# A change to a kernel

A Trainium2 kernel in raw Bass. Each change is traced through the code before it is run; then its result is given, and at the end why.

## The inputs

From the reference program:

~~~python
kernel_name = 'mk_dlrm_tower_d1_rec_r8_8940a3'
~~~

The reference program's inputs, by name, type and shape:

~~~text
r_dense_features: float32 [512, 128]
ids: int32 [512, 26]
tbl_0: float32 [12500, 128]
tbl_1: float32 [12500, 128]
tbl_2: float32 [1250, 128]
tbl_3: float32 [1250, 128]
tbl_4: float32 [125000, 128]
tbl_5: float32 [12500, 128]
tbl_6: float32 [1000, 128]
tbl_7: float32 [1250, 128]
tbl_8: float32 [1000, 128]
tbl_9: float32 [12500, 128]
tbl_10: float32 [1250, 128]
tbl_11: float32 [1000, 128]
tbl_12: float32 [1250, 128]
tbl_13: float32 [1000, 128]
tbl_14: float32 [1000, 128]
tbl_15: float32 [12500, 128]
tbl_16: float32 [12500, 128]
tbl_17: float32 [1000, 128]
tbl_18: float32 [1000, 128]
tbl_19: float32 [12500, 128]
tbl_20: float32 [1000, 128]
tbl_21: float32 [1250, 128]
tbl_22: float32 [1250, 128]
tbl_23: float32 [12500, 128]
tbl_24: float32 [1250, 128]
tbl_25: float32 [1000, 128]
W_top1: float32 [607, 512]
b_top1: float32 [512]
W_top2: float32 [512, 256]
b_top2: float32 [256]
W_top3: float32 [256, 1]
~~~

## The kernel

This version passes the check below.

~~~python
import concourse.bass as bass
from concourse import mybir
from concourse.alu_op_type import AluOpType
from contextlib import ExitStack
fp32 = mybir.dt.float32
fp32r = mybir.dt.float32r
i32 = mybir.dt.int32
ACT = mybir.ActivationFunctionType
BATCH, D, FIELDS = 512, 128, 26
NV = FIELDS + 1
TB = 128
TILES = BATCH // TB
N1, N2 = 512, 256
C1 = N1 // 128
QUADS, Q = 4, 32
SLOTS = NV - 1
ZC = -(-SLOTS // QUADS)
ZHALF = (ZC + 1) // 2
BIAS_ROW = Q * (SLOTS - QUADS * (ZC - 1))
GRP = 4
FOUR = Q * (QUADS - 1) + NV
VPAD = Q
SHARE = 125
PICKED_FIRST, PICKED_LATER = [8, 17, 18, 20], [11, 13, 14, 25]
PICKED = PICKED_FIRST + PICKED_LATER
NP, NF = len(PICKED), len(PICKED_FIRST)
ACT_LOTS = [0, 2, 2, 2, 1, 1, 1, 2]
BATCH_K = 8
GRAMS = TB // QUADS // BATCH_K
WARM_UP = 24
def runs(vectors):
    out = []
    for v in vectors:
        r = out[-1] if out else []
        if r and len(r) < GRP and (len(r) == 1 or v - r[-1] == r[1] - r[0]):
            r.append(v)
        else:
            out.append([v])
    return out
def span(run):
    return slice(run[0], run[-1] + 1, run[1] - run[0] if len(run) > 1 else 1)
GROUPS = [runs([v for v in range(1, NV) if v - 1 not in fields]) for fields in (PICKED_FIRST, PICKED)]
NG = len(GROUPS[0])
assert len(GROUPS[1]) == NG
EVEN, ODD = len(range(0, NG, 2)), len(range(1, NG, 2))
WHOLE = [0] + [f + 1 for f in PICKED]
WHOLE_RUNS = runs(WHOLE[:1 + NF]) + runs(WHOLE[1 + NF:])
FIRST_RUNS = len(runs(WHOLE[:1 + NF]))
AFTER_PRODUCTS, IN_LAYER1, AFTER_LAYER1 = range(0, 2), range(2, 4), range(4, NG)
BEFORE = 6
FIRST_TURNS = [[], [0], [1], [2, 3], [4], [5]]
RING = 28
def groups(t):
    return GROUPS[min(t, 1)]
SEQUENCE = [(t, g, v) for t in range(TILES) for g, group in enumerate(groups(t)) for v in group]
TURN_OF = {(t, v): n for n, (t, g, v) in enumerate(SEQUENCE)}
def place(t, v):
    return TURN_OF[t, v] % RING
def last_turn(t, v):
    n = TURN_OF[t, v] - RING
    return SEQUENCE[n][0] * NG + SEQUENCE[n][1] + 1 if n >= 0 else 0
def samples(m):
    return slice(0 if m < NF else TB, BATCH)
def pair_row(i):
    return D + i * (NV - 1) - i * (i - 1) // 2
def chunk_rows(c):
    return BIAS_ROW + 1 if c == ZC - 1 else 128
W1_PIECES = [range(c, min(c + 2, ZC)) for c in range(0, ZC, 2)]
def piece_of(i):
    return i // QUADS // len(W1_PIECES[0])
def slots_of(n):
    return range(QUADS * W1_PIECES[n][0], min(QUADS * (W1_PIECES[n][-1] + 1), SLOTS))
def dlrm_tower(nc, dense, ids, ids_by_field, tables, w1, b1, w2, b2, w3, out):
    LOTS = tables[PICKED[0]].shape[0] // SHARE
    DVE_LOTS = [LOTS - n for n in ACT_LOTS]
    for f in PICKED:
        assert LOTS * SHARE == tables[f].shape[0]
    with ExitStack() as ctx:
        def sb(name, shape, dt=fp32):
            return ctx.enter_context(nc.sbuf_tensor(name, shape, dt))
        def pb(name, shape):
            return ctx.enter_context(nc.psum_tensor(name, shape, fp32))
        def sem(name):
            return ctx.enter_context(nc.semaphore(name))
        idx = sb("idx", [TB, TILES, FIELDS], i32)
        idb = sb("idb", [128, 2, BATCH], i32)
        rowid = sb("rowid", [128, LOTS])
        minus_rowid = sb("minus_rowid", [128, LOTS])
        distance = sb("distance", [SHARE, max(ACT_LOTS), BATCH])
        raw = sb("raw", [SHARE, 2, LOTS, D])
        hi = sb("hi", [SHARE, 2, LOTS, D], fp32r)
        lo = sb("lo", [SHARE, 2, LOTS, D], fp32r)
        onehot = sb("onehot", [SHARE, 2, LOTS, BATCH], fp32r)
        whole = sb("whole", [D, 1 + NP, BATCH])
        drows = sb("drows", [TB, TILES, D])
        rows = sb("rows", [TB, RING, D])
        vecT = sb("vecT", [D, Q, QUADS, VPAD])
        dhi = sb("dhi", [D, TB], fp32r)
        dlo = sb("dlo", [D, TB], fp32r)
        pairs = sb("pairs", [128, ZC, TB])
        phi = sb("phi", [128, ZC, TB], fp32r)
        plo = sb("plo", [128, ZC, TB], fp32r)
        ident = sb("ident", [128, 128])
        w1d = sb("w1d", [D, 2, N1])
        wdhi = sb("wdhi", [D, N1], fp32r)
        wdlo = sb("wdlo", [D, N1], fp32r)
        w1z = sb("w1z", [128, ZC, N1])
        wzhi = sb("wzhi", [128, ZC, N1], fp32r)
        wzlo = sb("wzlo", [128, ZC, N1], fp32r)
        w2s = sb("w2s", [128, C1, N2])
        b2s = sb("b2s", [128, N2])
        w3s = sb("w3s", [128, N2])
        h1 = sb("h1", [TB, C1, 128])
        h1T = sb("h1T", [128, C1, TB])
        h2 = sb("h2", [TB, N2])
        weighted = sb("weighted", [TB, N2])
        y = sb("y", [TB, TILES])
        turned = [pb(f"turned{k}", [128, GRP, TB]) for k in range(2)]
        gram = [pb(f"gram{k}", [128, BATCH_K, 128]) for k in range(2)]
        picked_acc = [gram[k][:, 0:GRP, :].rearrange("p a b -> p (a b)") for k in range(2)]
        h1p = pb("h1p", [TB, N1])
        h1Tp = pb("h1Tp", [128, C1, TB])
        h2p = h1Tp[:, 0:N2 // TB, :].rearrange("p a b -> p (a b)")
        def flat(bank):
            return bank[:, 0:C1 // 2, :].rearrange("p a b -> p (a b)")
        last_h1p = [h1p[:, 0:N1 // 2], flat(gram[0])]
        last_h1Tp = [h1Tp[:, 0:C1 // 2, :], gram[1][:, 0:C1 // 2, :]]
        last_h2p = flat(turned[0])
        ids_in = sem("ids_in")
        idb_in = [sem(f"idb_in{k}") for k in range(2)]
        table_in = [sem(f"table_in{k}") for k in range(2)]
        dense_in = sem("dense_in")
        zeros_dve = sem("zeros_dve")
        zeros_act = sem("zeros_act")
        w1z_in = [sem(f"w1z_in{n}") for n in range(len(W1_PIECES))]
        w1d_in = sem("w1d_in")
        small_in = sem("small_in")
        gathered = [[sem(f"gathered{k}_{g}") for g in range(NG)] for k in range(2)]
        ident_zero = sem("ident_zero")
        ident_ready = sem("ident_ready")
        rowid_ready = sem("rowid_ready")
        pads_zero = sem("pads_zero")
        ones_ready = sem("ones_ready")
        w1d_added = sem("w1d_added")
        w1_hi = sem("w1_hi")
        w1_lo = sem("w1_lo")
        minus_ready = sem("minus_ready")
        distance_ready = sem("distance_ready")
        hi_ready = sem("hi_ready")
        lo_ready = sem("lo_ready")
        marked_dve = sem("marked_dve")
        marked_act = sem("marked_act")
        picked = sem("picked")
        dense_turned = sem("dense_turned")
        dense_kept = sem("dense_kept")
        kept = sem("kept")
        turn_done = sem("turn_done")
        vec_dve = sem("vec_dve")
        vec_act = sem("vec_act")
        spread = sem("spread")
        dhi_ready = sem("dhi_ready")
        dlo_ready = sem("dlo_ready")
        gram_done = sem("gram_done")
        pairs_dve = sem("pairs_dve")
        pairs_act = sem("pairs_act")
        phi_ready = sem("phi_ready")
        plo_ready = sem("plo_ready")
        h1_done = sem("h1_done")
        h1_ready = sem("h1_ready")
        h1T_done = sem("h1T_done")
        h1T_ready = sem("h1T_ready")
        h2_done = sem("h2_done")
        h2_ready = sem("h2_ready")
        y_ready = sem("y_ready")
        stored = sem("stored")
        block = ctx.enter_context(nc.Block())
        def parts(c):
            return slice(c[0], c[-1] + 1)
        @block.sync
        def _(sp):
            def load_table(m):
                f, k = PICKED[m], m % 2
                if m >= 2:
                    sp.wait_ge(lo_ready, m - 1)
                src = tables[f].rearrange("(p c) d -> p c d", c=LOTS)
                cut = SHARE - SHARE % 15
                for a, b in ((0, cut), (cut, SHARE)):
                    sp.dma_start(raw[a:b, k, :, :], src[a:b, :, :]).then_inc(table_in[k], 16)
            def load_ids(m):
                if m >= 2:
                    sp.wait_ge(marked_dve, sum(DVE_LOTS[:m - 1]))
                    if sum(ACT_LOTS[:m - 1]):
                        sp.wait_ge(marked_act, sum(ACT_LOTS[:m - 1]))
                f = PICKED[m]
                sp.dma_start(idb[:, m % 2, :],
                             ids_by_field[f:f + 1, :].to_broadcast([128, BATCH])).then_inc(idb_in[m % 2], 16)
            def load_w1z(a, b):
                for i in range(a, b):
                    p = Q * (i % QUADS)
                    sp.dma_start(w1z[p + i + 1:p + NV, i // QUADS, :],
                                 w1[pair_row(i):pair_row(i) + NV - 1 - i, :]).then_inc(w1z_in[piece_of(i)], 16)
            sp.dma_start(idx[:, :, :], ids.rearrange("(t p) f -> p t f", p=TB)).then_inc(ids_in, 16)
            load_ids(0)
            load_table(0)
            load_ids(1)
            load_table(1)
            sp.dma_start(drows[:, :, :], dense.rearrange("(t p) d -> p t d", p=TB)).then_inc(dense_in, 16)
            sp.wait_ge(zeros_dve, 1)
            sp.wait_ge(zeros_act, 1)
            load_w1z(0, 8)
            load_ids(2)
            load_table(2)
            load_w1z(8, 12)
            load_ids(3)
            load_table(3)
            sp.dma_start(w1d[:, 0, :], w1[0:D, :]).then_inc(w1d_in, 16)
            sp.dma_start(w1d[:, 1, :], w1[w1.shape[0] - D:, :]).then_inc(w1d_in, 16)
            load_w1z(12, 16)
            load_ids(4)
            load_table(4)
            load_w1z(16, 20)
            load_ids(5)
            load_table(5)
            load_w1z(20, SLOTS)
            sp.dma_start(w1z[BIAS_ROW:BIAS_ROW + 1, ZC - 1, :], b1).then_inc(w1z_in[-1], 16)
            for m in range(6, NP):
                load_ids(m)
                load_table(m)
            sp.dma_start(w2s[:, :, :], w2.rearrange("(c p) n -> p c n", p=128)).then_inc(small_in, 16)
            sp.dma_start(b2s[:, :], b2.to_broadcast([128, N2])).then_inc(small_in, 16)
            sp.dma_start(w3s[:, :], w3.to_broadcast([128, N2])).then_inc(small_in, 16)
            sp.wait_ge(y_ready, TILES)
            sp.dma_start(out, y[:, :]).then_inc(stored, 16)
            sp.wait_ge(stored, 16)
        @block.gpsimd
        def _(pool):
            nc.gpsimd.iota(rowid[:, :], pattern=[[1, LOTS]], base=0, channel_multiplier=LOTS,
                           allow_small_or_imprecise_dtypes=True).then_inc(rowid_ready, 1)
            nc.gpsimd.memset(ident[:, :], 0.0).then_inc(ident_zero, 1)
            pool.wait_ge(ident_zero, 1)
            nc.gpsimd.affine_select(out=ident[:, :], in_=ident[:, :], compare_op=AluOpType.not_equal, fill=1.0,
                                    base=0, pattern=[[-1, 128]], channel_multiplier=1).then_inc(ident_ready, 1)
            pool.wait_ge(ids_in, 16)
            for t in range(TILES):
                for g, group in enumerate(groups(t)):
                    for v in group:
                        if last_turn(t, v):
                            pool.wait_ge(turn_done, last_turn(t, v))
                        pool.indirect_dma_start(rows[:, place(t, v), :], None, tables[v - 1][:, :],
                                                bass.IndirectOffsetOnAxis(ap=idx[:, t, v - 1:v], axis=0)
                                                ).then_inc(gathered[t % 2][g], 16)
        @block.tensor
        def _(pe):
            def pick(m):
                k = m % 2
                if m >= 2:
                    pe.wait_ge(kept, m - 1)
                pe.wait_ge(hi_ready, m + 1)
                b = samples(m)
                for c in range(LOTS):
                    if c < DVE_LOTS[m]:
                        pe.wait_ge(marked_dve, sum(DVE_LOTS[:m]) + c + 1)
                    else:
                        pe.wait_ge(marked_act, sum(ACT_LOTS[:m]) + c - DVE_LOTS[m] + 1)
                    nc.tensor.matmul(picked_acc[k][:, b], hi[:, k, c, :], onehot[:, k, c, b], start=(c == 0), stop=False)
                pe.wait_ge(lo_ready, m + 1)
                for c in range(LOTS):
                    last = nc.tensor.matmul(picked_acc[k][:, b], lo[:, k, c, :], onehot[:, k, c, b],
                                            start=False, stop=(c == LOTS - 1))
                last.then_inc(picked, 1)
            def turn(t, g, free=True):
                group = groups(t)[g]
                pe.wait_ge(gathered[t % 2][g], 16 * sum(len(groups(n)[g]) for n in range(t % 2, t + 1, 2)))
                if free:
                    if g % 2 == 0:
                        pe.wait_ge(vec_dve, t * EVEN + g // 2)
                    else:
                        pe.wait_ge(vec_act, t * ODD + g // 2)
                for n, v in enumerate(group):
                    last = nc.tensor.transpose(turned[g % 2][:, n, :], rows[:, place(t, v), :], ident[:, :])
                last.then_inc(turn_done, 1)
            def products(t):
                pe.wait_ge(vec_dve, t * EVEN + EVEN)
                pe.wait_ge(vec_act, t * ODD + ODD)
                pe.wait_ge(spread, FIRST_RUNS + t * len(WHOLE_RUNS))
                if t == 0:
                    pe.wait_ge(kept, BEFORE)
                for n in range(GRAMS):
                    if n >= 2:
                        pe.wait_ge(pairs_dve, t * GRAMS + n - 1)
                        pe.wait_ge(pairs_act, t * GRAMS + n - 1)
                    for k in range(BATCH_K):
                        four = vecT[:, n * BATCH_K + k, :, :]
                        last = nc.tensor.matmul(gram[n % 2][0:FOUR, k, 0:QUADS * SLOTS],
                                                four.rearrange("p s v -> p (s v)")[:, 0:FOUR],
                                                four[:, :, 0:SLOTS], start=True, stop=True)
                    last.then_inc(gram_done, 1)
            def layer1(t, between, acc=h1p[:, :], cols=slice(0, N1)):
                pe.wait_ge(dhi_ready, t + 1)
                pe.wait_ge(dlo_ready, t + 1)
                if t == 0:
                    pe.wait_ge(w1_hi, 1)
                    pe.wait_ge(w1_lo, 1)
                nc.tensor.matmul(acc, dhi[:, :], wdhi[:, cols], start=True, stop=False)
                nc.tensor.matmul(acc, dhi[:, :], wdlo[:, cols], start=False, stop=False)
                nc.tensor.matmul(acc, dlo[:, :], wdhi[:, cols], start=False, stop=False)
                for half, chunks in enumerate((range(ZHALF), range(ZHALF, ZC))):
                    if half == 1:
                        between()
                    pe.wait_ge(phi_ready, t * 2 + half + 1)
                    if t == 0:
                        pe.wait_ge(w1_hi, 1 + len(W1_PIECES) * (half + 1) // 2)
                        pe.wait_ge(w1_lo, 1 + len(W1_PIECES) * (half + 1) // 2)
                    for c in chunks:
                        k = chunk_rows(c)
                        nc.tensor.matmul(acc, phi[0:k, c, :], wzhi[0:k, c, cols], start=False, stop=False)
                        nc.tensor.matmul(acc, phi[0:k, c, :], wzlo[0:k, c, cols], start=False, stop=False)
                    pe.wait_ge(plo_ready, t * 2 + half + 1)
                    for c in chunks:
                        k = chunk_rows(c)
                        last = nc.tensor.matmul(acc, plo[0:k, c, :], wzhi[0:k, c, cols],
                                                start=False, stop=(c == ZC - 1))
                last.then_inc(h1_done, 1)
            def turn_hidden(t):
                for n in range(C1):
                    if n % (C1 // 2) == 0:
                        pe.wait_ge(h1_ready, t * 2 + n // (C1 // 2) + 1)
                    if n == 0 and t > 0:
                        pe.wait_ge(h2_ready, t)
                    last = nc.tensor.transpose(h1Tp[:, n, :], h1[:, n, :], ident[:, :])
                last.then_inc(h1T_done, 1)
            def turn_last_hidden(half):
                pe.wait_ge(h1_ready, (TILES - 1) * 2 + half + 1)
                if half == 0:
                    pe.wait_ge(h2_ready, TILES - 1)
                for n in range(C1 // 2):
                    last = nc.tensor.transpose(last_h1Tp[half][:, n, :], h1[:, half * C1 // 2 + n, :], ident[:, :])
                last.then_inc(h1T_done, 1)
            def last_layers():
                t = TILES - 1
                layer1(t, lambda: None, last_h1p[0], slice(0, N1 // 2))
                layer1(t, lambda: turn_last_hidden(0), last_h1p[1], slice(N1 // 2, N1))
                nc.tensor.matmul(last_h2p, pairs[BIAS_ROW:BIAS_ROW + 1, ZC - 1, :], b2s[BIAS_ROW:BIAS_ROW + 1, :],
                                 start=True, stop=False)
                turn_last_hidden(1)
                for half in range(2):
                    pe.wait_ge(h1T_ready, t + half + 1)
                    for n in range(half * C1 // 2, (half + 1) * C1 // 2):
                        last = nc.tensor.matmul(last_h2p, h1T[:, n, :], w2s[:, n, :], start=False, stop=(n == C1 - 1))
                last.then_inc(h2_done, 1)
            def layer2(t):
                pe.wait_ge(h1T_ready, t + 1)
                if t == 0:
                    pe.wait_ge(small_in, 48)
                for n in range(C1):
                    last = nc.tensor.matmul(h2p, h1T[:, n, :], w2s[:, n, :], start=(n == 0), stop=(n == C1 - 1))
                last.then_inc(h2_done, 1)
            pe.wait_ge(ident_ready, 1)
            for n in range(WARM_UP):
                nc.tensor.transpose(h1Tp[:, n % C1, :], ident[:, :], ident[:, :])
            for m in range(BEFORE):
                pick(m)
                if m == 0:
                    pe.wait_ge(dense_in, 16)
                    for t in range(TILES):
                        last = nc.tensor.transpose(turned[1][:, t, :], drows[:, t, :], ident[:, :])
                    last.then_inc(dense_turned, 1)
                for g in FIRST_TURNS[m]:
                    if g == 1:
                        pe.wait_ge(dense_kept, 1)
                    turn(0, g, free=(g > 1))
            for t in range(TILES):
                more = t + 1 < TILES
                products(t)
                if t == 0:
                    for m in range(BEFORE, NP):
                        pe.wait_ge(pairs_dve, GRAMS - 1 if m == BEFORE else GRAMS)
                        pe.wait_ge(pairs_act, GRAMS - 1 if m == BEFORE else GRAMS)
                        pick(m)
                        if m < BEFORE + 2:
                            turn(1, m - BEFORE)
                else:
                    for g in AFTER_PRODUCTS if more else ():
                        turn(t + 1, g)
                    layer2(t - 1)
                if more:
                    layer1(t, lambda: [turn(t + 1, g) for g in IN_LAYER1])
                    for g in AFTER_LAYER1:
                        turn(t + 1, g)
                    turn_hidden(t)
            last_layers()
        def pairs_copy(copy, s, n):
            for jm in range(QUADS):
                slots = len(range(jm, SLOTS, QUADS))
                a = s * SLOTS + jm
                last = copy(pairs[jm * Q:jm * Q + NV, 0:slots, s * Q + n * BATCH_K:s * Q + (n + 1) * BATCH_K],
                            gram[n % 2][s * Q:s * Q + NV, :, a:a + (slots - 1) * QUADS + 1:QUADS]
                            .rearrange("p k c -> p c k"))
            return last
        def vec_copy(copy, group, g):
            return copy(vecT[:, :, :, span(group)].rearrange("p k s v -> p v s k"),
                        turned[g % 2][:, 0:len(group), :].rearrange("p v (s k) -> p v s k", k=Q))
        @block.vector
        def _(dve):
            def rest(out, whole_value, upper):
                return nc.vector.tensor_tensor(out, whole_value, upper.bitcast(fp32), AluOpType.subtract)
            def mark(m):
                k = m % 2
                dve.wait_ge(idb_in[k], 16 * (m // 2 + 1))
                if m >= 2:
                    dve.wait_ge(picked, m - 1)
                b = samples(m)
                for c in range(DVE_LOTS[m]):
                    nc.vector.tensor_scalar(onehot[:, k, c, b], idb[0:SHARE, k, b], rowid[0:SHARE, c:c + 1],
                                            None, AluOpType.is_equal).then_inc(marked_dve, 1)
                dve.wait_ge(hi_ready, m + 1)
                rest(lo[:, k, :, :], raw[:, k, :, :], hi[:, k, :, :]).then_inc(lo_ready, 1)
            def w1d_sum():
                dve.wait_ge(w1d_in, 32)
                nc.vector.tensor_tensor(w1d[:, 0, :], w1d[:, 0, :], w1d[:, 1, :], AluOpType.add).then_inc(w1d_added, 1)
            def w1d_rest():
                dve.wait_ge(w1_hi, 1)
                rest(wdlo[:, :], w1d[:, 0, :], wdhi[:, :]).then_inc(w1_lo, 1)
            def w1_rest(n):
                c = parts(W1_PIECES[n])
                dve.wait_ge(w1_hi, n + 2)
                rest(wzlo[:, c, :], w1z[:, c, :], wzhi[:, c, :]).then_inc(w1_lo, 1)
            def group_copies(t, which, groups=GROUPS[1]):
                for g in which:
                    if g % 2 == 0:
                        dve.wait_ge(turn_done, t * NG + g + 1)
                        vec_copy(nc.vector.tensor_copy, groups[g], g).then_inc(vec_dve, 1)
            def batch_copies(t, n):
                dve.wait_ge(gram_done, t * GRAMS + n + 1)
                pairs_copy(nc.vector.tensor_copy, 0, n)
                pairs_copy(nc.vector.tensor_copy, 1, n).then_inc(pairs_dve, 1)
            def pairs_rest(t):
                for half, c in enumerate((slice(0, ZHALF), slice(ZHALF, ZC))):
                    dve.wait_ge(phi_ready, t * 2 + half + 1)
                    rest(plo[:, c, :], pairs[:, c, :], phi[:, c, :]).then_inc(plo_ready, 1)
            def dense_rest(t):
                dve.wait_ge(dhi_ready, t + 1)
                rest(dlo[:, :], whole[:, 0, bass.ds(t * TB, TB)], dhi[:, :]).then_inc(dlo_ready, 1)
            def output(t):
                dve.wait_ge(h2_done, t + 1)
                nc.vector.tensor_tensor(h2[:, :], h2p, b2s[:, :], AluOpType.add).then_inc(h2_ready, 1)
                dve.wait_ge(h2_ready, t + 1)
                nc.vector.scalar_tensor_tensor(weighted[:, :], h2[:, :], 0.0, w3s[:, :], AluOpType.max, AluOpType.mult,
                                               accum_out=y[:, bass.ds(t, 1)]).then_inc(y_ready, 1)
            nc.vector.memset(w1z[:, 0:ZHALF, :], 0.0).then_inc(zeros_dve, 1)
            dve.wait_ge(rowid_ready, 1)
            mark(0)
            mark(1)
            mark(2)
            group_copies(0, [0], GROUPS[0])
            mark(3)
            w1d_sum()
            mark(4)
            group_copies(0, [2], GROUPS[0])
            mark(5)
            group_copies(0, [4], GROUPS[0])
            w1d_rest()
            dense_rest(0)
            dve.wait_ge(pads_zero, 2)
            nc.vector.memset(pairs[BIAS_ROW:BIAS_ROW + 1, ZC - 1, :], 1.0).then_inc(ones_ready, 1)
            mark(6)
            batch_copies(0, 0)
            w1_rest(0)
            batch_copies(0, 1)
            w1_rest(1)
            batch_copies(0, 2)
            batch_copies(0, 3)
            mark(7)
            w1_rest(2)
            w1_rest(3)
            pairs_rest(0)
            with dve.Fori(0, TILES - 1) as t:
                group_copies(t + 1, range(NG))
                dense_rest(t + 1)
                for n in range(GRAMS):
                    batch_copies(t + 1, n)
                pairs_rest(t + 1)
                output(t)
            dve.wait_ge(y_ready, TILES - 1)
            dve.wait_ge(h2_done, TILES)
            nc.vector.scalar_tensor_tensor(weighted[:, :], last_h2p, 0.0, w3s[:, :], AluOpType.max, AluOpType.mult,
                                           accum_out=y[:, TILES - 1:TILES]).then_inc(y_ready, 1)
        @block.scalar
        def _(act):
            def upper(m):
                k = m % 2
                act.wait_ge(table_in[k], 32 * (m // 2 + 1))
                if m >= 2:
                    act.wait_ge(picked, m - 1)
                nc.scalar.copy(hi[:, k, :, :], raw[:, k, :, :]).then_inc(hi_ready, 1)
                act.wait_ge(idb_in[k], 16 * (m // 2 + 1))
                mine, before, b = range(DVE_LOTS[m], LOTS), sum(ACT_LOTS[:m]), samples(m)
                if before:
                    act.wait_ge(marked_act, before)
                for n, c in enumerate(mine):
                    nc.scalar.activation(distance[:, n, b], idb[0:SHARE, k, b], ACT.Abs,
                                         bias=minus_rowid[0:SHARE, c:c + 1]).then_inc(distance_ready, 1)
                for n, c in enumerate(mine):
                    act.wait_ge(distance_ready, before + n + 1)
                    nc.scalar.activation(onehot[:, k, c, b], distance[:, n, b], ACT.Relu,
                                         bias=1.0, scale=-1.0).then_inc(marked_act, 1)
            def w1d_upper():
                act.wait_ge(w1d_added, 1)
                nc.scalar.copy(wdhi[:, :], w1d[:, 0, :]).then_inc(w1_hi, 1)
            def w1_upper(n):
                c = parts(W1_PIECES[n])
                act.wait_ge(w1z_in[n], 16 * (len(slots_of(n)) + (n == len(W1_PIECES) - 1)))
                nc.scalar.copy(wzhi[:, c, :], w1z[:, c, :]).then_inc(w1_hi, 1)
            def keep(m):
                act.wait_ge(picked, m + 1)
                nc.scalar.copy(whole[:, 1 + m, samples(m)], picked_acc[m % 2][:, samples(m)]).then_inc(kept, 1)
            def spread_whole(t, which=range(len(WHOLE_RUNS))):
                for n in which:
                    run, at = WHOLE_RUNS[n], sum(len(r) for r in WHOLE_RUNS[:n])
                    nc.scalar.copy(vecT[:, :, :, span(run)].rearrange("p k s v -> p v s k"),
                                   whole[:, at:at + len(run), bass.ds(t * TB, TB)]
                                   .rearrange("p v (s k) -> p v s k", k=Q)).then_inc(spread, 1)
            def dense_upper(t):
                nc.scalar.copy(dhi[:, :], whole[:, 0, bass.ds(t * TB, TB)]).then_inc(dhi_ready, 1)
            def group_copies(t, which, groups=GROUPS[1]):
                for g in which:
                    if g % 2 == 1:
                        act.wait_ge(turn_done, t * NG + g + 1)
                        vec_copy(nc.scalar.copy, groups[g], g).then_inc(vec_act, 1)
            def batch_copies(t, n):
                act.wait_ge(gram_done, t * GRAMS + n + 1)
                pairs_copy(nc.scalar.copy, 2, n)
                pairs_copy(nc.scalar.copy, 3, n).then_inc(pairs_act, 1)
            def pairs_upper(t):
                act.wait_ge(pairs_dve, t * GRAMS + GRAMS)
                act.wait_ge(pairs_act, t * GRAMS + GRAMS)
                for c in (slice(0, ZHALF), slice(ZHALF, ZC)):
                    nc.scalar.copy(phi[:, c, :], pairs[:, c, :]).then_inc(phi_ready, 1)
            def hidden(t):
                act.wait_ge(h1_done, t + 1)
                for half in range(2):
                    n = slice(half * C1 // 2, (half + 1) * C1 // 2)
                    nc.scalar.activation(h1[:, n, :], h1p[:, :].rearrange("b (n k) -> b n k", k=128)[:, n, :],
                                         ACT.Relu).then_inc(h1_ready, 1)
            def hidden_turned(t):
                act.wait_ge(h1T_done, t + 1)
                nc.scalar.copy(h1T[:, :, :], h1Tp[:, :, :]).then_inc(h1T_ready, 1)
            act.wait_ge(rowid_ready, 1)
            nc.scalar.mul(minus_rowid[:, :], rowid[:, :], -1.0).then_inc(minus_ready, 1)
            act.wait_ge(zeros_dve, 1)
            nc.scalar.copy(w1z[:, ZHALF:ZC, :], w1z[:, 0:ZC - ZHALF, :]).then_inc(zeros_act, 1)
            act.wait_ge(minus_ready, 1)
            act.wait_ge(ident_ready, 1)
            nc.scalar.mul(vecT[:, :, :, NV:VPAD].rearrange("p k s v -> p (k s) v"),
                          ident[:, :].unsqueeze(2).to_broadcast([128, 128, VPAD - NV]), 0.0).then_inc(pads_zero, 1)
            upper(0)
            nc.scalar.mul(pairs[:, :, :], ident[:, :].unsqueeze(1).to_broadcast([128, ZC, 128]), 0.0
                          ).then_inc(pads_zero, 1)
            upper(1)
            keep(0)
            act.wait_ge(dense_turned, 1)
            nc.scalar.copy(whole[:, 0, :], turned[1][:, :, :].rearrange("p a b -> p (a b)")).then_inc(dense_kept, 1)
            upper(2)
            keep(1)
            upper(3)
            keep(2)
            group_copies(0, [1], GROUPS[0])
            upper(4)
            keep(3)
            group_copies(0, [3], GROUPS[0])
            w1d_upper()
            upper(5)
            act.wait_ge(kept, NF)
            act.wait_ge(dense_kept, 1)
            act.wait_ge(pads_zero, 2)
            dense_upper(0)
            spread_whole(0, range(FIRST_RUNS))
            keep(4)
            keep(5)
            group_copies(0, [5], GROUPS[0])
            upper(6)
            w1_upper(0)
            act.wait_ge(pads_zero, 2)
            act.wait_ge(ones_ready, 1)
            batch_copies(0, 0)
            w1_upper(1)
            batch_copies(0, 1)
            batch_copies(0, 2)
            batch_copies(0, 3)
            upper(7)
            pairs_upper(0)
            keep(6)
            w1_upper(2)
            w1_upper(3)
            keep(7)
            act.wait_ge(kept, NP)
            with act.Fori(0, TILES - 1) as t:
                spread_whole(t + 1)
                group_copies(t + 1, AFTER_PRODUCTS)
                group_copies(t + 1, IN_LAYER1)
                hidden(t)
                group_copies(t + 1, AFTER_LAYER1)
                hidden_turned(t)
                dense_upper(t + 1)
                for n in range(GRAMS):
                    batch_copies(t + 1, n)
                pairs_upper(t + 1)
            for half in range(2):
                n = slice(half * C1 // 2, (half + 1) * C1 // 2)
                act.wait_ge(h1_done, TILES + half)
                nc.scalar.activation(h1[:, n, :], last_h1p[half].rearrange("b (n k) -> b n k", k=128),
                                     ACT.Relu).then_inc(h1_ready, 1)
                act.wait_ge(h1T_done, TILES + half)
                nc.scalar.copy(h1T[:, n, :], last_h1Tp[half]).then_inc(h1T_ready, 1)
INPUTS = (["r_dense_features", "ids"] + [f"tbl_{f}" for f in range(FIELDS)]
          + ["W_top1", "b_top1", "W_top2", "b_top2", "W_top3"])
def kernel(**inputs):
    import numpy as np
    import concourse.bacc as bacc
    from concourse import mybir
    from concourse.bass_utils import run_bass_kernel_spmd as run
    nc = bacc.Bacc("TRN2", target_bir_lowering=False, num_devices=1)
    arrays, ap = {}, {}
    for name in INPUTS:
        a = np.asarray(inputs[name])
        if name in ("b_top1", "b_top2", "W_top3"):
            a = a.reshape(1, -1)
        a = np.ascontiguousarray(a)
        arrays["in_" + name] = a
        ap[name] = nc.dram_tensor("in_" + name, a.shape, mybir.dt.from_np(a.dtype), kind="ExternalInput").ap()
    arrays["in_ids_by_field"] = np.ascontiguousarray(arrays["in_ids"].T)
    ids_by_field = nc.dram_tensor("in_ids_by_field", (FIELDS, BATCH), mybir.dt.int32, kind="ExternalInput").ap()
    out = nc.dram_tensor("out_y", (TB, TILES), mybir.dt.float32, kind="ExternalOutput").ap()
    dlrm_tower(nc, ap["r_dense_features"], ap["ids"], ids_by_field, [ap[f"tbl_{f}"] for f in range(FIELDS)],
               ap["W_top1"], ap["b_top1"], ap["W_top2"], ap["b_top2"], ap["W_top3"], out)
    r = run(nc, [arrays], core_ids=[0])
    return r.results[0]["out_y"].T.reshape(BATCH, 1)
~~~

## The check

Each version is built for the chip and then run in the instruction-level simulator with its race detector on. The run must end, and the outputs must be finite and agree with the reference within bounds. A version can fail by a data race, a semaphore race, a deadlock, NaN or inf, wrong values, a read of memory that it has not written, or a refusal by the build. The simulator fills memory that was never written with NaN and refuses most reads of bytes that still belong to an earlier tile. The race detector takes semaphore waits and drains, with what follows from them, as order. Queue order serves between TensorE's matmuls and transposes, except in the row-tile case below; on another engine it does not order a compute instruction's write after an earlier compute instruction's read, whatever the distance. It also counts as data races, when nothing orders them, two engines on one PSUM bank and 32-partition quadrant, reads included; two matmuls from different row tiles of one tiling mode into one bank and quadrant; and two Pool instructions in which different Q7 cores both read or both write the same 16 partitions, the cores being counted from each operand's start partition. A wait on an engine's compute instruction covers its earlier compute instructions. Most reads of SBUF or PSUM bytes last written under another tensor's name are refused, padding included.

## Change 1, to the kernel above

~~~diff
--- before.py
+++ after.py
@@ -21,7 +21,7 @@
 FOUR = Q * (QUADS - 1) + NV
 VPAD = Q
 SHARE = 125
-PICKED_FIRST, PICKED_LATER = [8, 17, 18, 20], [11, 13, 14, 25]
+PICKED_FIRST, PICKED_LATER = [8, 17, 18, 20, 25], [11, 13, 14]
 PICKED = PICKED_FIRST + PICKED_LATER
 NP, NF = len(PICKED), len(PICKED_FIRST)
 ACT_LOTS = [0, 2, 2, 2, 1, 1, 1, 2]
@@ -48,7 +48,7 @@
 FIRST_RUNS = len(runs(WHOLE[:1 + NF]))
 AFTER_PRODUCTS, IN_LAYER1, AFTER_LAYER1 = range(0, 2), range(2, 4), range(4, NG)
 BEFORE = 6
-FIRST_TURNS = [[], [0], [1], [2, 3], [4], [5]]
+FIRST_TURNS = [[], [0], [1], [2, 3], [4], []]
 RING = 28
 def groups(t):
     return GROUPS[min(t, 1)]
@@ -251,7 +251,7 @@
                                                 ).then_inc(gathered[t % 2][g], 16)
         @block.tensor
         def _(pe):
-            def pick(m):
+            def pick(m, between=lambda: None):
                 k = m % 2
                 if m >= 2:
                     pe.wait_ge(kept, m - 1)
@@ -263,6 +263,7 @@
                     else:
                         pe.wait_ge(marked_act, sum(ACT_LOTS[:m]) + c - DVE_LOTS[m] + 1)
                     nc.tensor.matmul(picked_acc[k][:, b], hi[:, k, c, :], onehot[:, k, c, b], start=(c == 0), stop=False)
+                between()
                 pe.wait_ge(lo_ready, m + 1)
                 for c in range(LOTS):
                     last = nc.tensor.matmul(picked_acc[k][:, b], lo[:, k, c, :], onehot[:, k, c, b],
@@ -283,9 +284,9 @@
                 pe.wait_ge(vec_dve, t * EVEN + EVEN)
                 pe.wait_ge(vec_act, t * ODD + ODD)
                 pe.wait_ge(spread, FIRST_RUNS + t * len(WHOLE_RUNS))
-                if t == 0:
-                    pe.wait_ge(kept, BEFORE)
                 for n in range(GRAMS):
+                    if t == 0 and n < 2:
+                        pe.wait_ge(kept, BEFORE - 1 + n)
                     if n >= 2:
                         pe.wait_ge(pairs_dve, t * GRAMS + n - 1)
                         pe.wait_ge(pairs_act, t * GRAMS + n - 1)
@@ -359,7 +360,10 @@
             for n in range(WARM_UP):
                 nc.tensor.transpose(h1Tp[:, n % C1, :], ident[:, :], ident[:, :])
             for m in range(BEFORE):
-                pick(m)
+                if m == BEFORE - 1:
+                    pick(m, lambda: turn(0, NG - 1))
+                else:
+                    pick(m)
                 if m == 0:
                     pe.wait_ge(dense_in, 16)
                     for t in range(TILES):
@@ -570,14 +574,14 @@
             group_copies(0, [3], GROUPS[0])
             w1d_upper()
             upper(5)
+            act.wait_ge(dense_kept, 1)
+            dense_upper(0)
+            keep(4)
             act.wait_ge(kept, NF)
-            act.wait_ge(dense_kept, 1)
             act.wait_ge(pads_zero, 2)
-            dense_upper(0)
             spread_whole(0, range(FIRST_RUNS))
-            keep(4)
+            group_copies(0, [5], GROUPS[0])
             keep(5)
-            group_copies(0, [5], GROUPS[0])
             upper(6)
             w1_upper(0)
             act.wait_ge(pads_zero, 2)
~~~

### Trace

1. The diff in order.
 - `PICKED_FIRST/LATER`: field 25 moves to m=4, and fields 11, 13, 14 become m=5..7. This touches NF, GROUPS, WHOLE_RUNS, `samples`, the RING places and the `spread` counts.
 - `FIRST_TURNS`: turn (0,5) leaves the list.
 - `pick` gains `between()` between its hi and lo matmuls.
 - `products`: `kept` is waited per gram buffer.
 - Warm loop: m=5 calls `turn(0, NG - 1)` inside `pick`.
 - ACT: `dense_upper(0)` and `keep(4)` come before `spread_whole`, and `group_copies(0,[5])` before `keep(5)`.

2. Constants. NF=5. GROUPS[0] skips v 9, 18, 19, 21, 26: [1-4], [5-8], [10-13], [14-17], [20,22], [23,24,25]. That is 6 groups and 21 vectors. GROUPS[1] skips the same eight vectors as before: [1-4], [5-8], [10,11], [13,16], [17,20], [22-25]. That is 6 groups and 18 vectors. The NG assertion holds, and EVEN=ODD=3. The picked set is unchanged, so the table-size assertion sees the same tables.

3. Whole runs. WHOLE=[0,9,18,19,21,26,12,14,15]. The first part gives [0,9,18], [19,21], [26], so FIRST_RUNS=3. The later part gives [12,14], [15], for a total of 5. Is every vector filled at tile 0? Groups give 21, and the first runs give 0, 9, 18, 19, 21, 26: together 27 columns, each once. For t≥1, 18+9=27. The `at` values are 0, 3, 5, 6, 8, and row 8 is the last of the 9 in `whole`. A one-element run gives slice(26,27,1) or slice(15,16,1), both inside VPAD=32.

4. Does tile 0 read unwritten `whole`? `spread_whole(0, range(3))` reads rows 0..5, columns 0:128. Row 5 is m=4, and `samples(4)` is now 0:512, so `keep(4)` writes 0:512. Its matmuls, marks and relus use the same `b`, and `idb` is loaded for all 512. Rows 6..8 hold only 128:512 and are read only at t≥1, after `act.wait_ge(kept, NP)`. Every read byte is written.

5. Buffer reuse for the wider m=4. onehot[0] is rewritten after `picked`≥3, which means pick(2) is complete. `distance` is rewritten after `marked_act`≥before. The output 512 fp32 fills exactly one bank, the first of gram[0], and pick(4) waits `kept`≥3 for keep(2). The wider write is ordered.

6. Ring. Tile 0 is n=0..20, tile 1 is 21..38, tile 2 is 39..56, tile 3 is 57..74. Slots repeat at distance 28. n=28 (1,g1) waits `turn_done`≥1; n=38 waits for n=10, which is g2, value 3. n=39 waits for n=11, value 3. The last, n=74, waits for n=46, which is (2,g1), value 14. PE reaches 14 in `AFTER_PRODUCTS` turns of tile 2, before needing tile 3. No cycle appears.

7. Can a later tile's gather satisfy an earlier wait on `gathered[t % 2][g]`? Tile 2 g0 is issued after value 3, past turn (0,0). g1 starts after 4, g2 after 6, and g3 and g4 after 7. g5 has n=53, so it waits for n=25, value 8, past turn (0,5)=6. Tile 3 g0 waits for n=29, which is (1,g2), value 9, past 7; g1 waits for n=33 onward, value 11 or more, past 8; g2 waits for n=37, value 12, past 9; g3 and g4 wait at least 13; g5 has n=71, waits for n=43, value 14, past 12. Thresholds for g5 are 48 at t=0 and 16*(3+4)=112 at t=2, the sum of actual DMAs. The shared semaphores close.

8. The turn inside pick(5). Order of turns: 0, 1, 2, 3, 4, then 5 during pick(5), so `t * NG + g + 1` still counts correctly. Its transposes write turned[1], a one-bank tensor. The open accumulation sits in gram[1], another bank. Does it clear that group's bits? The Trainium skill's PSUM page confines a clear to the output's own bank, so the partial sum survives and the lo matmuls add to it. The bank's earlier reader, copy (0,3), is covered by `vec_act`≥2.

9. Deadlock around pick(5). PE needs `kept`≥4 (keep(3), before upper(5)), `hi_ready`≥6 and the marks from upper(5), `vec_act`≥2 from copies [1] and [3], and the gathers of tile 0, which wait for no turn. None needs pick(5) finished. ACT after upper(5): `dense_kept` is done; keep(4) needs `picked`≥5, posted by pick(4); `kept`≥5 is then met by keep(4) itself. Copy [5] needs `turn_done`≥6, posted before the lo matmuls; keep(5) needs `picked`≥6, whose `lo_ready`≥6 comes from DVE mark(5), which needs `hi_ready`≥6. This advances.

10. ACT same-engine reads. `dense_upper(0)` reads `whole` row 0 after the `dense_kept` wait. `spread_whole` reads rows 1..5 after `kept`≥5. The pads are finished by `pads_zero`≥2. vecT columns written by copy [5] are 23..25, disjoint from spread columns. DVE copies 20 and 22, also disjoint from 19 and 21. dhi has no earlier reader; `dense_rest(0)` waits `dhi_ready`.

11. Split `kept` wait. n=0 waits 5: keep(4) has read gram[0], and m=4 is its last user. n=1 waits 6: keep(5) has read gram[1]. Could n=0 on gram[0] meet keep(5)? That reads gram[1], with different banks (each gram is 4 KiB, two banks). n=2 waits `pairs_dve` and `pairs_act`≥1. PE's wait for `vec_act`≥3 covers copy [5], and `spread`≥3 covers column 26. DVE may copy batch 0 early: its `pads_zero` wait and the PE chain stand before it.

12. Later picks. pick(6) waits `kept`≥5 and pairs≥3, so batches 0 and 2 have left gram[0]; pick(7) waits `kept`≥6 and pairs≥4. turn(1,0) waits `vec_dve`≥3, turn(1,1) waits `vec_act`≥3. ACT reaches batch copy 0 after upper(6), which needs `picked`≥5 and table 6, loaded after `lo_ready`≥5. All are met.

13. Later tiles. `spread` thresholds are 8, 13, 18 against 3+5t increments. vecT overwrites at t+1 follow `gram_done` for all four batches. Field 25's tile-0 value comes through hi plus lo, the path the check already accepts for its other tiles.

14. The riskiest new access is the product write into gram[0] while ACT may still run keep(5); `kept`≥5, with gram[1] held until 6, closes it. No fault was found, so the forecast is a pass.

Verdict before the run: it passes the check (chance of passing: 95 in 100).

### Result

The version passed the check.

## Why change 1 passed

A near version deadlocked:

~~~text
DeadlockException: Deadlock detected!
simulate(): machine quiescent with 7 timeline(s) still parked — deadlock:
  Core 0: ACT waits for an instruction of its own.
  The program has branches, so an instruction said to be still to come may never run.
  Core 0: ACT is stuck at I-1475 (EventSemaphore, just before kernel.py:524): kept (Sem143) is 4 and must be >= 5. ACT I-1481 (TensorCopy, kernel.py:516) would add 1, but comes 5 instructions after this wait, on the same engine; 3 more instructions would add to it.
[cut]
~~~

From that version to this one:

~~~diff
--- before.py
+++ after.py
@@ -49,5 +49,5 @@
 AFTER_PRODUCTS, IN_LAYER1, AFTER_LAYER1 = range(0, 2), range(2, 4), range(4, NG)
 BEFORE = 6
-FIRST_TURNS = [[], [0], [1], [2, 3], [4], [5]]
+FIRST_TURNS = [[], [0], [1], [2, 3], [4], []]
 RING = 28
 def groups(t):
@@ -252,5 +252,5 @@
         @block.tensor
         def _(pe):
-            def pick(m):
+            def pick(m, between=lambda: None):
                 k = m % 2
                 if m >= 2:
@@ -264,4 +264,5 @@
                         pe.wait_ge(marked_act, sum(ACT_LOTS[:m]) + c - DVE_LOTS[m] + 1)
                     nc.tensor.matmul(picked_acc[k][:, b], hi[:, k, c, :], onehot[:, k, c, b], start=(c == 0), stop=False)
+                between()
                 pe.wait_ge(lo_ready, m + 1)
                 for c in range(LOTS):
@@ -284,7 +285,7 @@
                 pe.wait_ge(vec_act, t * ODD + ODD)
                 pe.wait_ge(spread, FIRST_RUNS + t * len(WHOLE_RUNS))
-                if t == 0:
-                    pe.wait_ge(kept, BEFORE)
                 for n in range(GRAMS):
+                    if t == 0 and n < 2:
+                        pe.wait_ge(kept, BEFORE - 1 + n)
                     if n >= 2:
                         pe.wait_ge(pairs_dve, t * GRAMS + n - 1)
@@ -360,5 +361,8 @@
                 nc.tensor.transpose(h1Tp[:, n % C1, :], ident[:, :], ident[:, :])
             for m in range(BEFORE):
-                pick(m)
+                if m == BEFORE - 1:
+                    pick(m, lambda: turn(0, NG - 1))
+                else:
+                    pick(m)
                 if m == 0:
                     pe.wait_ge(dense_in, 16)
@@ -571,12 +575,12 @@
             w1d_upper()
             upper(5)
+            act.wait_ge(dense_kept, 1)
+            dense_upper(0)
+            keep(4)
             act.wait_ge(kept, NF)
-            act.wait_ge(dense_kept, 1)
             act.wait_ge(pads_zero, 2)
-            dense_upper(0)
             spread_whole(0, range(FIRST_RUNS))
-            keep(4)
+            group_copies(0, [5], GROUPS[0])
             keep(5)
-            group_copies(0, [5], GROUPS[0])
             upper(6)
             w1_upper(0)
~~~

The riskiest place is ACT's order after `upper(5)`. The change makes NF 5, so field 25 (m=4) joins tile 0's spread. `act.wait_ge(kept, NF)` therefore needs five increments, and `kept` is raised only by the `keep` copies on ACT itself.

Here `keep(4)` stands before that wait. It needs `picked` at 5, which `pick(4)` posts before PE enters `pick(5)`, so the wait can be met.

In the near version the wait came first and `keep(4)` stood after `spread_whole`. The message says so: `kept` is 4, must be >= 5, and the copy that would add 1 comes 5 instructions after the wait on the same engine. In the original kernel the same order was safe because NF was 4 and `keep(0)` to `keep(3)` preceded the wait.

The deciding rule comes from the code and the message: a wait cannot be met by an increment behind it in its own engine's stream.

The early `turn(0, NG - 1)` inside `pick(5)` is harmless. It writes `turned[1]`, while the open sum is in the first bank of `gram[1]`, and the Trainium skill's PSUM page limits a clear to the output's own bank. It also posts `turn_done` 6 before the lo matmuls, so `group_copies(0, [5], GROUPS[0])` can stand before `keep(5)`.

The trace in hindsight. The forecast was right. Step 9 decided it: "`kept`≥5 is then met by keep(4) itself". Recounting gives 21 and 18 gathered vectors, runs of 3 and 5, ring values 3 and 14 and the gather threshold 112 as written, and `spread` thresholds 3, 8, 13, 18. The pass settles, for the simulator, the split `kept` wait of step 11 and the turn inside the open accumulation of step 8. Their behaviour on a chip is not run; step 8 rests there on the PSUM page's bank rule.

To carry over. When a change moves an item into the set that a count such as `NF` covers, check on the waiting engine that every increment making up the new count that this same engine issues stands before the wait.
